# A change to a kernel

A Trainium2 kernel in raw Bass. Each change is traced through the code before it is run; then its result is given, and at the end why.

## The inputs

The reference program's inputs, by name, type and shape:

~~~text
L0_attn_hidden_states: float32 [4, 512, 512]
L0_attn_q_weight: float32 [512, 512]
L0_attn_q_scale: float32 [512]
L0_attn_k_weight: float32 [128, 512]
L0_attn_k_scale: float32 [128]
L0_attn_v_weight: float32 [128, 512]
L0_attn_v_scale: float32 [128]
L0_attn_o_weight: float32 [512, 512]
L0_attn_o_scale: float32 [512]
L0_ffn_w1: float32 [1792, 512]
L0_ffn_mean_w1: float32 [1792, 512]
L0_ffn_w2: float32 [512, 1792]
L0_ffn_mean_w2: float32 [512, 1792]
L0_ffn_w3: float32 [1792, 512]
L0_ffn_mean_w3: float32 [1792, 512]
~~~

## The kernel

This version passes the check below. Parts that the changes do not touch are left out, as marked.

~~~python
import numpy as np
import concourse.bass as bass
from concourse import mybir
from contextlib import ExitStack
FP32 = mybir.dt.float32
FP32R = mybir.dt.float32r
BF16 = mybir.dt.bfloat16
I32 = mybir.dt.int32
ALU = mybir.AluOpType
ACT = mybir.ActivationFunctionType
AX = mybir.AxisListType
P = 128
BATCH, SEQ, HID = 4, 512, 512
HEADS, KV_HEADS = 32, 8
HEAD_DIM = HID // HEADS
REP = HEADS // KV_HEADS
GROUPS = BATCH * KV_HEADS
INTER = 1792
KT = HID // P
TT = SEQ // P
NT = BATCH * TT
IT = INTER // P
QT, KTILE, VTILE, OT = 0, 4, 5, 6
WTILES = 10
# ... lines 25 to 27 left out
GUARD = 1e6
# ... lines 29 to 31 left out
def positive(eng, sem, value):
    if not isinstance(value, int) or value > 0:
        eng.wait_ge(sem, value)
def settle(eng):
    eng.nop(nofuse=True)
class Chain:
    def __init__(self, eng, sem):
        self.eng, self.sem, self.base, self.k, self.saved = eng, sem, 0, 0, 0
    def link(self, ins):
        ins.then_inc(self.sem, 1)
        self.k += 1
        self.eng.wait_ge(self.sem, self.base + self.k)
    def enter(self, i, per):
        self.saved, self.per = self.base + self.k, per
        self.base, self.k = self.saved + i * per, 0
    def leave(self, times):
        assert self.k == self.per, (self.k, self.per)
        self.base, self.k = self.saved + times * self.per, 0
def decoder_layer(nc, x, q_w, q_s, k_w, k_s, v_w, v_s, o_w, o_s, w1, m1, w2, m2, w3, m3, out):
    ctx = ExitStack()
    def sem(name):
        return ctx.enter_context(nc.semaphore(name))
    def sems(name, n):
        return [sem(f"{name}{i}") for i in range(n)]
    def region(scope):
        return lambda name, shape, dt=FP32: scope.enter_context(nc.sbuf_tensor(name, shape, dt))
    q_dram = nc.dram_tensor("q_parts", [GROUPS, 2, HEAD_DIM, REP, SEQ], FP32, kind="Internal").ap()
    k_dram = nc.dram_tensor("k_stack", [GROUPS, 4 * HEAD_DIM, SEQ], FP32, kind="Internal").ap()
    fac_dram = nc.dram_tensor("factors", [2, WTILES, P], FP32, kind="Internal").ap()
    att_dram = nc.dram_tensor("attended", [GROUPS // 4, TT, P, 4 * 64], FP32, kind="Internal").ap()
    x1_dram = nc.dram_tensor("residual", [NT, P, HID], FP32, kind="Internal").ap()
    keep = region(ctx)
    ident = keep("ident", [P, P])
# ... lines 65 to 79 stand in the diff
        scl = sb("scl", [P, WTILES])
        wstat = sb("wstat", [P, 6, WTILES])
        stats = sb("stats", [P, NT, 6])
# ... lines 83 to 89 stand in the diff
        q_hi = sb("q_hi", [P, 5, SEQ], FP32R)
# ... lines 91 to 98 stand in the diff
        k_slot = [sb(f"k_slot{s}", [STACK, SEQ], FP32R) for s in range(4)]
        v_slot = [sb(f"v_slot{s}", [P, TT, 32]) for s in range(2)]
        probs = [sb(f"probs{s}", [P, REP, SEQ]) for s in range(2)]
        nmx = [sb(f"nmx{s}", [P, REP * TT]) for s in range(2)]
        shift = [sb(f"shift{s}", [REP * TT, 2, P], FP32R) for s in range(2)]
# ... lines 104 to 129 stand in the diff
        mn = [sb(f"mn{p}", [P, 3, HID]) for p in range(2)]
        sg = [sb(f"sg{p}", [P, 3, HID]) for p in range(2)]
        dsum = sb("dsum", [P, 3, IT])
        dtot = sb("dtot", [P, 3])
# ... lines 134 to 149 stand in the diff
    w_in = sems("w_in", 3)
    scl_in = sem("scl_in")
# ... lines 152 to 157 left out
    fac_in = sem("fac_in")
# ... lines 159 to 161 left out
    xn_ok = sems("xn_ok", 2)
    xT_ok = sems("xT_ok", 2)
    xh_ok = sems("xh_ok", 2)
    xl_ok = sems("xl_ok", 2)
# ... lines 166 to 169 left out
    ql_ok = sem("ql_ok")
    part_out = sems("part_out", 5)
# ... lines 172 to 179 stand in the diff
    vs_ok = sem("vs_ok")
    s_mm = sem("s_mm")
# ... lines 182 to 185 left out
    shift_in = sems("shift_in", 4)
# ... lines 187 to 190 left out
    uT_ok = sem("uT_ok")
    rec_ok = sem("rec_ok")
# ... lines 193 to 198 stand in the diff
    o_mm = sem("o_mm")
# ... lines 200 to 236 stand in the diff
    @block.sync
    def _(sp):
        for b in range(BATCH):
            sp.dma_start(x_sb[:, b * TT:(b + 1) * TT, :],
                         x[b].rearrange("(t p) c -> p t c", p=P)).then_inc(x_in[b], 16)
        sp.wait_ge(wstat_ok, 3)
# ... lines 243 to 251 stand in the diff
                for m in range(5):
                    for part, (src, ready) in enumerate(((q_hi, qh_ok), (q_lo, ql_ok))):
                        sp.wait_ge(ready, 5 * b + m + 1)
                        if m < 4:
                            for half_tile in range(2):
                                g = 8 * b + 2 * m + half_tile
                                dst = q_dram[bass.ds(g, 1), part].rearrange("o d j t -> (o j) d t")
                                rows = src[64 * half_tile:64 * half_tile + 64, m, :].bitcast(FP32)
                                sp.dma_start(dst, rows).then_inc(part_out[m], 16)
                        else:
                            for copy in range(2):
                                r = (2 * part + copy) * HEAD_DIM
                                dst = k_dram[bass.ds(8 * b, 8), r:r + HEAD_DIM, :]
                                sp.dma_start(dst, src[:, m, :].bitcast(FP32)).then_inc(part_out[m], 16)
        for m in range(5):
            sp.wait_ge(part_out[m], BATCH * 64)
        sp.wait_ge(v_ok, BATCH)
        sp.wait_ge(slot_init, 14)
        def load_group(g, s):
# ... lines 271 to 274 left out
            sp.dma_start(k_slot[s][0:SHIFT_ROW].bitcast(FP32),
                         k_dram[bass.ds(g, 1)].rearrange("o r t -> (o r) t")).then_inc(slot_in[s], 16)
        def load_shift(g, s):
            for part, ready in enumerate((sh_hi, sh_lo)):
                sp.wait_ge(ready, g + 1)
                sp.dma_start(q_slot[s][SHIFT_ROW + part:SHIFT_ROW + part + 1].bitcast(FP32).rearrange("o j (t c) -> o (j t) c", c=P),
                             shift[s % 2][:, part, :].bitcast(FP32)).then_inc(shift_in[s], 16)
        def store_att(i, s):
            sp.wait_ge(att_ok, 4 * i + s + 1)
# ... lines 284 to 288 left out
        def sp_steps(i, first=False, last=False):
            for s in range(4):
                g = 4 * i + s
                if not (last and s > 0):
                    positive(sp, t_mm, 16 * g)
# ... lines 294 to 296 left out
                if not (first and s == 0):
                    store_att(*((i, s - 1) if s else (i - 1, 3)))
        sp_steps(0, first=True)
        with sp.Fori(1, GROUPS // 4 - 1) as i:
            sp_steps(i)
        sp_steps(GROUPS // 4 - 1, last=True)
# ... lines 303 to 317 stand in the diff
                    e = 2 * i + p
                    sp.wait_ge(tile_done[p], 3 * (lap * (IT // 2) + i))
                    for k, (w, m) in enumerate(((w1, m1), (w3, m3))):
                        sp.dma_start(wn[p][:, k, :], w[bass.ds(e * P, P), :]).then_inc(wn_in[p], 16)
                        sp.dma_start(mn[p][:, k, :], m[bass.ds(e * P, P), :]).then_inc(wn_in[p], 16)
                    for w, dst in ((w2, wn), (m2, mn)):
# ... lines 324 to 338 stand in the diff
        pool.wait_ge(const_ok, 1)
        nc.gpsimd.affine_select(out=ident[:], in_=ident[:], compare_op=ALU.not_equal, fill=1.0, base=0,
                                pattern=[[-1, P]], channel_multiplier=1).then_inc(const_ok, 1)
        pool.wait_ge(const_ok, 2)
        nc.gpsimd.tensor_copy(ident16[:], ident[:]).then_inc(const_ok, 1)
# ... lines 344 to 346 left out
        pool.wait_ge(stat_ch, 2 * NT + 1)
# ... lines 348 to 356 left out
        pool.wait_ge(v_ok, BATCH)
        for m in range(5):
            pool.wait_ge(part_out[m], BATCH * 64)
# ... lines 360 to 364 left out
        def fill_values(g, s):
            settle(pool)
            nc.gpsimd.tensor_copy(v_slot[s][:, :, 0:HEAD_DIM],
                                  v_sb[:, bass.ds(g, 1), :, :].rearrange("p o t d -> p (o t) d")).then_inc(vs_ok, 1)
# ... lines 369 to 371 left out
        def pool_steps(base, first=False, last=False):
# ... lines 373 to 383 left out
                        fill_values(g + 1, (s + 1) % 2)
        pool_steps(0, first=True)
# ... lines 386 to 412 stand in the diff
        for src, t0, tiles in ((q_s, QT, 4), (k_s, KTILE, 1), (v_s, VTILE, 1), (o_s, OT, 4)):
            act.dma_start(scl[:, t0:t0 + tiles], src.rearrange("(t p) -> p t", p=P),
                          allow_slow_non_contiguous=True).then_inc(scl_in, 16)
        act.wait_ge(wstat_ok, 1)
        for m in range(WTILES):
# ... lines 418 to 420 left out
        with act.Fori(0, 2) as i:
            for p in range(2):
                b = 2 * i + p
                for kt in range(KT):
# ... lines 425 to 427 left out
                    nc.scalar.activation(xh[p][:, kt, :], BANK[kt], ACT.Copy).then_inc(xh_ok[p], 1)
# ... lines 429 to 436 left out
        act.wait_ge(v_ok, BATCH)
        def act_steps(base, first=False, last=False):
# ... lines 439 to 449 left out
        def copy_u(g):
            act.wait_ge(pv_mm, 4 * g + 4)
            positive(act, uT_ok, g)
            nc.scalar.activation(u_sb[:], BANK[6], ACT.Copy).then_inc(u_ok, 1)
        act_steps(0, first=True)
        with act.Fori(1, GROUPS // 4 - 1) as i:
            act_steps(4 * i)
        act_steps(GROUPS - 4, last=True)
# ... lines 458 to 472 stand in the diff
                act.wait_ge(wT_mm[p], 3 * i)
                nc.scalar.activation(sg[p][:], wn[p][:], ACT.Sign).then_inc(sg_ok[p], 1)
            for p in range(2):
                for k, dst in enumerate((w1T, w3T, w2T)):
# ... lines 477 to 502 stand in the diff
            dve.wait_ge(w_in[n], (16, 32, 16)[n])
            chain.link(v.tensor_reduce(wstat[:, 0, t0:t0 + tiles], w_nat[:, t0:t0 + tiles, :], AX.X, ALU.add,
                                       apply_absolute_value=True))
        chain.link(v.tensor_scalar(wstat[:, 1, :], wstat[:, 0, :], 1.0 / HID, 1e-8, ALU.mult, ALU.max))
        v.reciprocal(wstat[:, 2, :], wstat[:, 1, :]).then_inc(wstat_ok, 1)
        dve.wait_ge(scl_in, 64)
        chain.link(v.tensor_tensor(wstat[:, 5, :], wstat[:, 1, :], scl[:], ALU.mult))
        v.tensor_scalar(wstat[:, 3, :], wstat[:, 5, :], -FLT_MAX, FLT_MAX, ALU.max, ALU.min).then_inc(wstat_ok, 1)
        chain.link(v.tensor_scalar(wstat[:, 0, :], wstat[:, 5, :], 0.0, 0.0, ALU.mult, ALU.is_equal))
        v.tensor_scalar(wstat[:, 4, :], wstat[:, 0, :], -1.0, 1.0, ALU.mult, ALU.add).then_inc(wstat_ok, 1)
        for t in range(NT):
            dve.wait_ge(x_in[t // TT], 16)
            v.bn_stats(stats[:, t, :], x_sb[:, t, :]).then_inc(stat_ch, 1)
        for t in range(NT):
            dve.wait_ge(stat_ch, NT)
            v.bn_aggr(mv[:, t, :], stats[:, t, :]).then_inc(stat_ch, 1)
        dve.wait_ge(stat_ch, 2 * NT)
        v.tensor_scalar(ve[:], mv[:, :, 1], EPS, None, ALU.add).then_inc(stat_ch, 1)
        for m in range(WTILES):
            dve.wait_ge(sgnT_ok, m + 1)
            dst = signs[:, :, m * P:(m + 1) * P] if m < OT else signs_o[:, :, (m - OT) * P:(m - OT + 1) * P]
# ... lines 524 to 530 stand in the diff
                dve.wait_ge(xT_ok[p], 4 * i)
                v.tensor_scalar(xn[p][:, t, :], x_sb[:, bass.ds(tile, 1), :].rearrange("p o c -> p (o c)"),
# ... lines 533 to 539 stand in the diff
                for kt in range(KT):
                    dve.wait_ge(xh_ok[p], 4 * i + kt + 1)
                    v.tensor_tensor(xl[p][:, kt, :], BANK[kt], xh[p][:, kt, :].bitcast(FP32),
                                    ALU.subtract).then_inc(xl_ok[p], 1)
            for p in range(2):
                b = 2 * i + p
                for m in range(5):
# ... lines 547 to 551 left out
                    v.tensor_scalar(g_alt[:], y, GUARD, -GUARD, ALU.min, ALU.max)
                    chain.link(v.tensor_scalar(g_mask[:], y, wstat[:, 4, m:m + 1], 0.0, ALU.mult, ALU.is_equal))
                    settle(dve)
# ... lines 555 to 572 stand in the diff
                last.then_inc(v_ok, 1)
            chain.leave(2)
        for m in range(5):
            dve.wait_ge(part_out[m], BATCH * 64)
# ... lines 577 to 589 left out
        def split_shift(g, s, reused):
# ... lines 591 to 593 left out
            src = BANK[7][0:REP * TT, 0:P]
            v.tensor_scalar(shift[s % 2][:, 0, :], src, -SHIFT_MAX, SHIFT_MAX, ALU.max, ALU.min).then_inc(sh_hi, 1)
            dve.wait_ge(sh_hi, g + 1)
            v.scalar_tensor_tensor(shift[s % 2][:, 1, :], src, -SHIFT_MAX, shift[s % 2][:, 0, :].bitcast(FP32),
                                   ALU.max, ALU.subtract).then_inc(sh_lo, 1)
        def normalise(g, s, reused):
# ... lines 600 to 605 left out
            v.tensor_tensor(att[s % 2][:].rearrange("p t (j d) -> p (t j) d", d=HEAD_DIM), u[:, :, 0:HEAD_DIM],
                            u_rec[:].unsqueeze(2).to_broadcast([P, REP * TT, HEAD_DIM]), ALU.mult
                            ).then_inc(att_ok, 1)
        def dve_steps(i, first=False, last=False):
# ... lines 610 to 628 left out
        dve_steps(0, first=True)
        with dve.Fori(1, GROUPS // 4 - 1) as i:
            dve_steps(i)
        dve_steps(GROUPS // 4 - 1, last=True)
# ... lines 633 to 673 stand in the diff
                v.tensor_reduce(dsum[:, :, bass.ds(2 * i + p, 1)], wn[p][:], AX.X, ALU.add,
                                apply_absolute_value=True).then_inc(tile_done[p], 3)
        for p in range(2):
            dve.wait_ge(tile_done[p], 3 * (IT // 2))
        v.tensor_reduce(dtot[:], dsum[:], AX.X, ALU.add).then_inc(dtot_ok, 1)
        dve.wait_ge(ctot_mm, 1)
        v.tensor_scalar(coeff[:], BANK[7][:, 0:3], 1.0 / (INTER * HID), None, ALU.mult).then_inc(coeff_ok, 1)
        dve.wait_ge(coeff_ok, 1)
        with dve.Fori(0, IT // 2) as i:
            for p in range(2):
                dve.wait_ge(sg_ok[p], i + 1)
# ... lines 685 to 718 stand in the diff
            pe.wait_ge(sgn_ok, m + 1)
            positive(pe, signs_ok, m - 3)
            for kt in range(KT):
                last = tr(BANK[m % 4].bitcast(BF16)[:, kt * P:(kt + 1) * P], w_sgn[:, m, kt * P:(kt + 1) * P], ident16[:])
            last.then_inc(sgnT_ok, 1)
        pe.wait_ge(signs_ok, WTILES)
        with pe.Fori(0, 2) as i:
# ... lines 726 to 732 left out
            for p in range(2):
# ... lines 734 to 742 left out
                pe.wait_ge(vy_ok, b)
# ... lines 744 to 750 left out
        pe.wait_ge(v_ok, BATCH)
# ... lines 752 to 763 left out
        def transpose_maxima(g, s, before):
            pe.wait_ge(s_max, 8 * g + 8)
            positive(pe, att_ok, before)
            tr(BANK[7][0:REP * TT, 0:P], nmx[s % 2][:], ident[:]).then_inc(mT_ok, 1)
# ... lines 768 to 789 left out
        def pe_steps(i, first=False, last=False):
            for s in range(4):
                g = 4 * i + s
                for kt in range(TT):
# ... lines 794 to 804 left out
                    if kt == 2 and last and s == 3:
                        pe.wait_ge(att_ok, g - 1)
# ... lines 807 to 812 left out
        pe_steps(0, first=True)
        with pe.Fori(1, GROUPS // 4 - 1) as i:
            pe_steps(i)
        pe_steps(GROUPS // 4 - 1, last=True)
# ... lines 817 to 846 stand in the diff
                for k in range(3):
                    pe.wait_ge(tile_done[p], 3 * (IT // 2) + 3 * i + k + 1)
                    for t in range(TT):
                        last = tr(BANK[3 * p + k][:, t * P:(t + 1) * P], sg[p][:, k, t * P:(t + 1) * P], ident[:])
                    last.then_inc(wT_mm[p], 1)
        for p in range(2):
            pe.wait_ge(wT_ok[p], 3 * (IT // 2))
        pe.wait_ge(coeff_ok, 1)
        def three(o, lhs_hi, lhs_lo, rhs_hi, rhs_lo, first, final):
# ... lines 856 to 890 stand in the diff
        "L0_ffn_w1", "L0_ffn_mean_w1", "L0_ffn_w2", "L0_ffn_mean_w2", "L0_ffn_w3", "L0_ffn_mean_w3"]
_OUTS = [((BATCH, SEQ, HID), "float32")]
# ... lines 893 to 909 left out
~~~

## The check

Each version is built for the chip and then run in the instruction-level simulator with its race detector on. The run must end, and the outputs must be finite and agree with the reference within bounds. A version can fail by a data race, a semaphore race, a deadlock, NaN or inf, wrong values, a read of memory that it has not written, or a refusal by the build. The simulator fills memory that was never written with NaN and refuses most reads of bytes that still belong to an earlier tile.

## Change 1, to the kernel above

~~~diff
--- before.py
+++ after.py
@@ -65,15 +65,14 @@
     ident16 = keep("ident16", [P, P], BF16)
     half = keep("minus_half", [P, NT])
     ones = keep("ones", [P, P])
-    x2T = keep("x2T", [P, NT, SEQ])
+    signs_o = keep("signs_o", [P, KT, HID], FP32R)
+    fac_row = keep("fac_row", [P, 2, WTILES - VTILE, P])
     until_c = ExitStack()
     mid = region(until_c)
-    signs_o = mid("signs_o", [P, KT, HID], FP32R)
-    fac_row = mid("fac_row", [P, 2, WTILES, P])
-    x_sb = mid("x_sb", [P, NT, HID])
     v_sb = mid("v_sb", [P, GROUPS, TT, HEAD_DIM])
     with ExitStack() as scope:
         sb = region(scope)
+        x_sb = sb("x_sb", [P, NT, HID])
         w_nat = sb("w_nat", [P, WTILES, HID])
         w_sgn = sb("w_sgn", [P, WTILES, HID], BF16)
         signs = sb("signs_qkv", [P, KT, BIT_IN], FP32R)
@@ -83,7 +82,7 @@
         mv = sb("mv", [P, NT, 2])
         ve = sb("ve", [P, NT])
         rstd = sb("rstd", [P, NT])
-        xn = [x2T[:, TT * p:TT * p + TT, :] for p in range(2)]
+        xn = [sb(f"xn{p}", [P, TT, HID]) for p in range(2)]
         xh = [sb(f"xh{p}", [P, KT, SEQ], FP32R) for p in range(2)]
         xl = [sb(f"xl{p}", [P, KT, SEQ], FP32R) for p in range(2)]
         yq = [w_nat[:, 5 * p:5 * p + 5, :] for p in range(2)]
@@ -91,8 +90,7 @@
         q_lo = sb("q_lo", [P, 5, SEQ], FP32R)
         g_mask = sb("g_mask", [P, SEQ], I32)
         g_alt = sb("g_alt", [P, SEQ])
-        vy = x2T[:, 2 * TT, :].rearrange("p (t c) -> p t c", c=P)
-        vz = sb("vz", [P, TT, P])
+        vy = sb("vy", [P, TT, P])
     with ExitStack() as scope:
         sb = region(scope)
         q_slot = [sb(f"q_slot{s}", [STACK, REP, SEQ], FP32R) for s in range(4)]
@@ -104,26 +102,24 @@
         u_sb = sb("u_sb", [P, SEQ])
         u_rec = sb("u_rec", [P, REP * TT])
         att = [sb(f"att{s}", [P, TT, 64]) for s in range(2)]
-    with ExitStack() as scope:
-        sb = region(scope)
-        an = [sb(f"an{p}", [P, TT, HID]) for p in range(1)]
-        ah = [sb(f"ah{p}", [P, KT, SEQ], FP32R) for p in range(1)]
-        al = [sb(f"al{p}", [P, KT, SEQ], FP32R) for p in range(1)]
-        oy = [sb(f"oy{p}", [P, SEQ]) for p in range(1)]
-        o_mask = sb("o_mask", [P, SEQ], I32)
-        o_alt = sb("o_alt", [P, SEQ])
-        oz = sb("oz", [P, SEQ])
-        x1 = sb("x1", [P, TT, HID])
-        st2 = sb("st2", [P, TT, 6])
-        mv2 = sb("mv2", [P, TT, 2])
-        ve2 = sb("ve2", [P, TT])
-        rstd2 = sb("rstd2", [P, TT])
-        xn2 = sb("xn2", [P, TT, HID])
     until_c.close()
     late = region(ctx)
     w1T = late("w1T", [P, IT, HID])
     w3T = late("w3T", [P, IT, HID])
     w2T = late("w2T", [P, IT, HID])
+    fxh = late("fxh", [P, KT, SEQ], FP32R)
+    fxl = late("fxl", [P, KT, SEQ], FP32R)
+    an = late("an", [P, TT, HID])
+    ah = late("ah", [P, KT, SEQ], FP32R)
+    al = late("al", [P, KT, SEQ], FP32R)
+    x1 = late("x1", [P, TT, HID])
+    oy = late("oy", [P, SEQ])
+    o_mask = late("o_mask", [P, SEQ], I32)
+    o_alt = late("o_alt", [P, SEQ])
+    st2 = late("st2", [P, TT, 6])
+    mv2 = late("mv2", [P, TT, 2])
+    ve2 = late("ve2", [P, TT])
+    rstd2 = late("rstd2", [P, TT])
     with ExitStack() as scope:
         sb = region(scope)
         wn = [sb(f"wn{p}", [P, 3, HID]) for p in range(2)]
@@ -134,16 +130,14 @@
         coeff = sb("coeff", [P, 3])
     with ExitStack() as scope:
         sb = region(scope)
-        wh = [sb(f"wh{p}", [P, 3, HID], FP32R) for p in range(2)]
-        wl = [sb(f"wl{p}", [P, 3, HID], FP32R) for p in range(2)]
-        fxh = sb("fxh", [P, KT, SEQ], FP32R)
-        fxl = sb("fxl", [P, KT, SEQ], FP32R)
-        gate = [sb(f"gate{p}", [P, SEQ]) for p in range(2)]
-        hid = [sb(f"hid{p}", [P, SEQ]) for p in range(2)]
+        wh = [sb(f"wh{p}", [P, 2, HID], FP32R) for p in range(2)]
+        wl = [sb(f"wl{p}", [P, 2, HID], FP32R) for p in range(2)]
+        dh = [sb(f"dh{p}", [P, HID], FP32R) for p in range(2)]
+        dl = [sb(f"dl{p}", [P, HID], FP32R) for p in range(2)]
+        gate = sb("gate", [P, SEQ])
         hh = [sb(f"hh{p}", [P, SEQ], FP32R) for p in range(2)]
         hl = [sb(f"hl{p}", [P, SEQ], FP32R) for p in range(2)]
-        x1r = sb("x1r", [P, TT, HID])
-        ob = [sb(f"ob{p}", [P, HID]) for p in range(2)]
+        res = [sb(f"res{p}", [P, HID]) for p in range(2)]
     psum = ctx.enter_context(nc.psum_tensor("psum", [P, 8, 512], FP32))
     BANK = [psum[:, i, :] for i in range(8)]
     x_in = sems("x_in", BATCH)
@@ -172,8 +166,6 @@
     v_mm = sems("v_mm", 2)
     vy_ok = sem("vy_ok")
     v_ok = sem("v_ok")
-    def w_source(m):
-        return {0: q_w, 1: q_w, 2: q_w, 3: q_w, 4: k_w, 5: v_w}.get(m, o_w)
     slot_in = sems("slot_in", 4)
     cleared = sem("cleared")
     slot_init = sem("slot_init")
@@ -193,6 +185,7 @@
     att_ok = sem("att_ok")
     att_out = sems("att_out", 2)
     an_in = sem("an_in")
+    x_again = sem("x_again")
     aT_ok = sem("aT_ok")
     ah_ok = sem("ah_ok")
     al_ok = sem("al_ok")
@@ -200,37 +193,41 @@
     oy_ok = sem("oy_ok")
     x1_ok = sem("x1_ok")
     x1_out = sem("x1_out")
+    c_ch = sem("c_ch")
     ve2_ok = sem("ve2_ok")
     rstd2_ok = sem("rstd2_ok")
     xn2_ok = sem("xn2_ok")
     x2T_mm = sem("x2T_mm")
-    x2T_ok = sem("x2T_ok")
-    c_ch = sem("c_ch")
+    fxh_ok = sem("fxh_ok")
+    fxl_ok = sem("fxl_ok")
     wn_in = sems("wn_in", 2)
     d_ok = sems("d_ok", 2)
+    tile_done = sems("tile_done", 2)
     dtot_ok = sem("dtot_ok")
     ctot_mm = sem("ctot_mm")
     coeff_ok = sem("coeff_ok")
     sg_ok = sems("sg_ok", 2)
-    tile_done = sems("tile_done", 2)
     wT_mm = sems("wT_mm", 2)
     wT_ok = sems("wT_ok", 2)
-    fxh_ok = sem("fxh_ok")
-    fxl_ok = sem("fxl_ok")
-    wh_a = sems("wh_a", 2)
-    wh_p = sems("wh_p", 2)
-    wl_ok = sems("wl_ok", 2)
-    g_mm = sems("g_mm", 2)
-    u_mm = sems("u_mm", 2)
-    silu_ok = sems("silu_ok", 2)
-    h_ok = sems("h_ok", 2)
-    hh_ok = sems("hh_ok", 2)
-    hl_ok = sems("hl_ok", 2)
-    d_mm = sems("d_mm", 2)
-    x1r_in = sem("x1r_in")
-    ob_ok = sem("ob_ok")
+    wh_ok = sem("wh_ok")
+    wl_ok = sem("wl_ok")
+    dh_ok = sem("dh_ok")
+    dl_ok = sem("dl_ok")
+    g_mm = sem("g_mm")
+    u_mm = sem("u_mm")
+    silu_ok = sem("silu_ok")
+    h_ok = sem("h_ok")
+    hh_ok = sem("hh_ok")
+    hl_ok = sem("hl_ok")
+    d_mm = sem("d_mm")
+    res_in = sems("res_in", 2)
+    res_ok = sem("res_ok")
     out_done = sems("out_done", 2)
     LAST_G = GROUPS - 1
+    GATE, UP, DOWN = 0, 1, 2
+    NORM_BANK = (6, 7, GATE, UP)
+    NORM_STEP = KT + TT
+    CREDIT = 2
     S_AHEAD = 14
     S_USES = GROUPS * 8
     block = ctx.enter_context(nc.Block())
@@ -243,9 +240,10 @@
         sp.dma_start(fac_dram.rearrange("a w p -> p a w"), wstat[:, 3:5, :],
                      allow_slow_non_contiguous=True).then_inc(fac_out, 16)
         sp.wait_ge(fac_out, 16)
-        sp.dma_start(fac_row[:].rearrange("p a w c -> p (a w c)"),
-                     fac_dram.rearrange("a w p -> (a w p)").unsqueeze(0).to_broadcast([P, 2 * WTILES * P])
-                     ).then_inc(fac_in, 16)
+        for a in range(2):
+            sp.dma_start(fac_row[:, a].rearrange("p w c -> p (w c)"),
+                         fac_dram[a, VTILE:].rearrange("w p -> (w p)").unsqueeze(0).to_broadcast([P, (WTILES - VTILE) * P])
+                         ).then_inc(fac_in, 16)
         with sp.Fori(0, 2) as i:
             for p in range(2):
                 b = 2 * i + p
@@ -303,15 +301,18 @@
         store_att(GROUPS // 4 - 1, 3)
         for s in range(2):
             sp.wait_ge(att_out[s], 16 * GROUPS // 2)
-        with sp.Fori(0, BATCH) as b:
-            sp.wait_ge(aT_ok, 4 * b)
+        def load_batch(b):
+            settle(sp)
             for part in range(2):
-                sp.dma_start(an[0][:, :, 256 * part:256 * part + 256],
+                sp.dma_start(an[:, :, 256 * part:256 * part + 256],
                              att_dram[bass.ds(2 * b + part, 1)].rearrange("o t p c -> (o p) t c")).then_inc(an_in, 16)
+            sp.dma_start(x1[:], x[bass.ds(b, 1)].rearrange("o (t p) c -> (o p) t c", p=P)).then_inc(x_again, 16)
+        def store_residual(b):
             sp.wait_ge(x1_ok, 4 * (b + 1))
+            settle(sp)
             sp.dma_start(x1_dram[bass.ds(4 * b, 4)].rearrange("t p c -> p t c"), x1[:]).then_inc(x1_out, 16)
-        sp.wait_ge(x2T_ok, NT)
-        sp.wait_ge(x1_out, 16 * BATCH)
+        load_batch(0)
+        store_residual(0)
         with sp.Fori(0, 2) as lap:
             with sp.Fori(0, IT // 2) as i:
                 for p in range(2):
@@ -324,15 +325,40 @@
                         sp.dma_start(dst[p][:, 2, :].rearrange("p (t c) -> p t c", c=P),
                                      w[:, bass.ds(e * P, P)].rearrange("(t p) c -> p t c", p=P)
                                      ).then_inc(wn_in[p], 16)
-        with sp.Fori(0, BATCH) as b:
-            sp.wait_ge(ob_ok, 4 * b)
-            sp.dma_start(x1r[:], x1_dram[bass.ds(4 * b, 4)].rearrange("t p c -> p t c")).then_inc(x1r_in, 16)
+        def finish_batch(b):
+            def load_res(t):
+                settle(sp)
+                sp.dma_start(res[t % 2][:], x1_dram[bass.ds(4 * b + t, 1)].rearrange("o p c -> (o p) c")
+                             ).then_inc(res_in[t % 2], 16)
+            sp.wait_ge(x1_out, 16 * (b + 1))
+            settle(sp)
+            load_res(0)
+            load_res(1)
             for t in range(TT):
-                sp.wait_ge(ob_ok, 4 * b + t + 1)
+                sp.wait_ge(res_ok, 4 * b + t + 1)
+                settle(sp)
                 sp.dma_start(out[bass.ds(b, 1), t * P:(t + 1) * P, :].rearrange("o p c -> (o p) c"),
-                             ob[t % 2][:]).then_inc(out_done[t % 2], 16)
+                             res[t % 2][:]).then_inc(out_done[t % 2], 16)
+                if t < 2:
+                    sp.wait_ge(out_done[t % 2], 32 * b + 16)
+                    load_res(t + 2)
         for p in range(2):
-            sp.wait_ge(out_done[p], 16 * NT // 2)
+            sp.wait_ge(wT_mm[p], 3 * (IT // 2))
+        with sp.Fori(0, BATCH - 1) as b:
+            sp.wait_ge(x2T_mm, 4 * (b + 1))
+            settle(sp)
+            sp.wait_ge(x1_out, 16 * (b + 1))
+            settle(sp)
+            sp.wait_ge(xn2_ok, 4 * (b + 1))
+            load_batch(b + 1)
+            store_residual(b + 1)
+            finish_batch(b)
+            for p in range(2):
+                sp.wait_ge(out_done[p], 32 * (b + 1))
+                settle(sp)
+        finish_batch(BATCH - 1)
+        for p in range(2):
+            sp.wait_ge(out_done[p], 32 * BATCH)
     @block.gpsimd
     def _(pool):
         nc.gpsimd.memset(ident[:], 0.0).then_inc(const_ok, 1)
@@ -386,27 +412,36 @@
         with pool.Fori(1, GROUPS // 4 - 1) as i:
             pool_steps(4 * i)
         pool_steps(GROUPS - 4, last=True)
-        with pool.Fori(0, BATCH) as b:
+        def norm_factor(b):
             pool.wait_ge(ve2_ok, b + 1)
             nc.gpsimd.tensor_tensor(rstd2[:], ve2[:], half[:, 0:TT], ALU.pow).then_inc(rstd2_ok, 1)
+        norm_factor(0)
         with pool.Fori(0, 2) as lap:
             with pool.Fori(0, IT // 2) as i:
                 for p in range(2):
                     use = lap * (IT // 2) + i
                     pool.wait_ge(wn_in[p], 96 * (use + 1))
                     nc.gpsimd.tensor_tensor(wn[p][:], wn[p][:], mn[p][:], ALU.subtract).then_inc(d_ok[p], 1)
-        with pool.Fori(0, BATCH) as b:
-            with pool.Fori(0, IT // 2) as i:
-                for p in range(2):
-                    use = (IT // 2) * b + i
-                    pool.wait_ge(d_mm[p], use)
-                    pool.wait_ge(wT_ok[0], 3 * (IT // 2))
-                    pool.wait_ge(wT_ok[1], 3 * (IT // 2))
-                    settle(pool)
-                    nc.gpsimd.tensor_copy(wh[p][:, 2, :], w2T[:, bass.ds(2 * i + p, 1), :].rearrange("p o c -> p (o c)")
-                                          ).then_inc(wh_p[p], 1)
+        def split_down(b, e, src, parity):
+            n = IT * b + e
+            pool.wait_ge(d_mm, CREDIT + n - 1)
+            settle(pool)
+            nc.gpsimd.tensor_copy(dh[parity][:], w2T[:, bass.ds(src, 1), :].rearrange("p o c -> p (o c)")
+                                  ).then_inc(dh_ok, 1)
+        for p in range(2):
+            pool.wait_ge(wT_ok[p], 3 * (IT // 2))
+        with pool.Fori(0, BATCH - 1) as b:
+            for e in range(NORM_STEP + 1):
+                split_down(b, e, e, e % 2)
+            norm_factor(b + 1)
+            for e in range(NORM_STEP + 1, IT):
+                split_down(b, e, e, e % 2)
+        with pool.Fori(0, IT // 2) as i:
+            for p in range(2):
+                split_down(BATCH - 1, 2 * i + p, 2 * i + p, p)
     @block.scalar
     def _(act):
+        act.nop(nofuse=True).then_inc(silu_ok, CREDIT)
         for n, (src, t0, tiles) in enumerate(((q_w, QT, 4), (k_w, KTILE, 1), (v_w, VTILE, 1), (o_w, OT, 4))):
             act.dma_start(w_nat[:, t0:t0 + tiles, :], src.rearrange("(t p) c -> p t c", p=P)
                           ).then_inc(w_in[(0, 1, 1, 2)[n]], 16)
@@ -458,15 +493,18 @@
         copy_u(LAST_G)
         act.wait_ge(att_out[0], 16 * GROUPS // 2)
         act.wait_ge(att_out[1], 16 * GROUPS // 2)
-        with act.Fori(0, BATCH) as b:
-            for kt in range(KT):
-                act.wait_ge(aT_ok, 4 * b + kt + 1)
-                act.wait_ge(o_mm, 4 * b)
-                nc.scalar.activation(ah[0][:, kt, :], BANK[kt], ACT.Copy).then_inc(ah_ok, 1)
-            for kt in range(KT):
-                act.wait_ge(x2T_mm, 4 * b + kt + 1)
-                nc.scalar.activation(x2T[:, bass.ds(4 * b + kt, 1), :].rearrange("p o c -> p (o c)"), BANK[kt],
-                                     ACT.Copy).then_inc(x2T_ok, 1)
+        def hi_attended(b, kt):
+            act.wait_ge(aT_ok, 4 * b + kt + 1)
+            positive(act, o_mm, 4 * b)
+            nc.scalar.activation(ah[:, kt, :], BANK[6 + kt % 2], ACT.Copy).then_inc(ah_ok, 1)
+        def hi_norm(b, kt):
+            act.wait_ge(x2T_mm, 4 * b + kt + 1)
+            positive(act, u_mm, IT * b)
+            nc.scalar.activation(fxh[:, kt, :], BANK[NORM_BANK[kt]], ACT.Copy).then_inc(fxh_ok, 1)
+        for kt in range(KT):
+            hi_attended(0, kt)
+        for kt in range(KT):
+            hi_norm(0, kt)
         with act.Fori(0, IT // 2) as i:
             for p in range(2):
                 act.wait_ge(d_ok[p], IT // 2 + i + 1)
@@ -477,26 +515,43 @@
                     act.wait_ge(wT_mm[p], 3 * i + k + 1)
                     nc.scalar.activation(dst[:, bass.ds(2 * i + p, 1), :].rearrange("p o c -> p (o c)"),
                                          BANK[3 * p + k], ACT.Copy).then_inc(wT_ok[p], 1)
-        with act.Fori(0, BATCH) as b:
+        def hi_gate_up(n, src, parity):
+            if n is not None:
+                act.wait_ge(u_mm, n - 1)
+            for k, w in enumerate((w1T, w3T)):
+                nc.scalar.activation(wh[parity][:, k, :], w[:, bass.ds(src, 1), :].rearrange("p o c -> p (o c)"),
+                                     ACT.Copy).then_inc(wh_ok, 1)
+        def act_tile(b, e, nxt, p):
+            n = IT * b + e
+            act.wait_ge(g_mm, n + 1)
+            act.wait_ge(hl_ok, CREDIT + n)
+            nc.scalar.activation(gate[:], BANK[GATE], ACT.Silu).then_inc(silu_ok, 1)
+            act.wait_ge(h_ok, CREDIT + n + 1)
+            act.wait_ge(d_mm, CREDIT + n - 1)
+            nc.scalar.activation(hh[p][:], gate[:], ACT.Copy).then_inc(hh_ok, 1)
+            if nxt is not None:
+                hi_gate_up(n + 2, nxt, p)
+        for p in range(2):
+            act.wait_ge(wT_ok[p], 3 * (IT // 2))
+        for p in range(2):
+            hi_gate_up(None, p, p)
+        with act.Fori(0, BATCH - 1) as b:
+            for e in range(IT):
+                act_tile(b, e, (e + 2) % IT, e % 2)
+                if e < KT:
+                    hi_attended(b + 1, e)
             for kt in range(KT):
-                act.wait_ge(u_mm[0], (IT // 2) * b)
-                act.wait_ge(u_mm[1], (IT // 2) * b)
-                nc.scalar.activation(fxh[:, kt, :], x2T[:, bass.ds(4 * b + kt, 1), :].rearrange("p o c -> p (o c)"),
-                                     ACT.Copy).then_inc(fxh_ok, 1)
-            with act.Fori(0, IT // 2) as i:
-                for p in range(2):
-                    use = (IT // 2) * b + i
-                    act.wait_ge(d_mm[p], use)
-                    for k, src in enumerate((w1T, w3T)):
-                        nc.scalar.activation(wh[p][:, k, :], src[:, bass.ds(2 * i + p, 1), :].rearrange("p o c -> p (o c)"),
-                                             ACT.Copy).then_inc(wh_a[p], 1)
-                    act.wait_ge(g_mm[p], use + 1)
-                    act.wait_ge(h_ok[p], use)
-                    nc.scalar.activation(gate[p][:], BANK[p], ACT.Silu).then_inc(silu_ok[p], 1)
-                    act.wait_ge(h_ok[p], use + 1)
-                    nc.scalar.activation(hh[p][:], hid[p][:], ACT.Copy).then_inc(hh_ok[p], 1)
+                hi_norm(b + 1, kt)
+        with act.Fori(0, IT // 2 - 1) as i:
+            for p in range(2):
+                act_tile(BATCH - 1, 2 * i + p, 2 * i + p + 2, p)
+        for e in range(IT - 2, IT):
+            act_tile(BATCH - 1, e, None, e % 2)
     @block.vector
     def _(dve):
+        dve.nop(nofuse=True).then_inc(h_ok, CREDIT)
+        dve.nop(nofuse=True).then_inc(hl_ok, CREDIT)
+        dve.nop(nofuse=True).then_inc(res_ok, CREDIT)
         v = nc.vector
         chain = Chain(dve, dve_ch)
         for n, (t0, tiles) in enumerate(((QT, 4), (KTILE, 2), (OT, 4))):
@@ -524,7 +579,7 @@
             src = BANK[m % 4].bitcast(BF16)[:, 0:HID].rearrange("p (t c) -> p t c", c=P)
             v.tensor_copy(dst, src).then_inc(signs_ok, 1)
         dve.wait_ge(rstd_ok, 1)
-        dve.wait_ge(fac_in, 16)
+        dve.wait_ge(fac_in, 32)
         def norm(i, p):
             for t in range(TT):
                 tile = 4 * (2 * i + p) + t
@@ -533,7 +588,7 @@
                                 mv[:, bass.ds(tile, 1), 0:1].rearrange("p o c -> p (o c)"),
                                 rstd[:, bass.ds(tile, 1)], ALU.subtract, ALU.mult).then_inc(xn_ok[p], 1)
         with dve.Fori(0, 2) as i:
-            chain.enter(i, 2 * (5 + 3))
+            chain.enter(i, 2 * (5 + 2))
             for p in range(2):
                 norm(i, p)
             for p in range(2):
@@ -555,18 +610,17 @@
                     v.copy_predicated(g_alt[:], g_mask[:], y).then_inc(yg_ok, 1)
                     dve.wait_ge(qh_ok, 5 * b + m + 1)
                     v.tensor_tensor(q_lo[:, m, :], g_alt[:], q_hi[:, m, :].bitcast(FP32), ALU.subtract).then_inc(ql_ok, 1)
-                row = [fac_row[:, a, VTILE, :].unsqueeze(1).to_broadcast([P, TT, P]) for a in range(2)]
+                row = [fac_row[:, a, 0, :].unsqueeze(1).to_broadcast([P, TT, P]) for a in range(2)]
                 alt = g_alt[:].rearrange("p (t c) -> p t c", c=P)
                 mask = g_mask[:].rearrange("p (t c) -> p t c", c=P)
                 dve.wait_ge(v_mm[p], i + 1)
-                v.tensor_tensor(vy, BANK[7].rearrange("p (t c) -> p t c", c=P), row[0], ALU.mult).then_inc(vy_ok, 1)
+                v.tensor_tensor(vy[:], BANK[7].rearrange("p (t c) -> p t c", c=P), row[0], ALU.mult).then_inc(vy_ok, 1)
                 dve.wait_ge(vy_ok, b + 1)
                 dve.wait_ge(ql_ok, 5 * (b + 1))
-                v.tensor_scalar(alt, vy, GUARD, -GUARD, ALU.min, ALU.max)
-                chain.link(v.tensor_tensor(vz[:], vy, row[1], ALU.mult))
-                chain.link(v.tensor_scalar(mask, vz[:], 0.0, None, ALU.is_equal))
+                v.tensor_scalar(alt, vy[:], GUARD, -GUARD, ALU.min, ALU.max)
+                chain.link(v.scalar_tensor_tensor(mask, vy[:], 0.0, row[1], ALU.mult, ALU.is_equal))
                 settle(dve)
-                chain.link(v.copy_predicated(alt, mask, vy))
+                chain.link(v.copy_predicated(alt, mask, vy[:]))
                 for kv in range(KV_HEADS):
                     last = v.tensor_copy(v_sb[:, bass.ds(8 * b + kv, 1), :, :].rearrange("p o t d -> p (o t) d"),
                                          alt[:, :, kv * HEAD_DIM:(kv + 1) * HEAD_DIM])
@@ -633,41 +687,50 @@
         normalise(LAST_G, 3, 16 * (GROUPS // 2 - 1))
         for p in range(2):
             dve.wait_ge(att_out[p], 16 * GROUPS // 2)
-        with dve.Fori(0, BATCH) as b:
-            chain.enter(b, TT * 7 + 1)
-            for kt in range(KT):
-                dve.wait_ge(ah_ok, 4 * b + kt + 1)
-                v.tensor_tensor(al[0][:, kt, :], BANK[kt], ah[0][:, kt, :].bitcast(FP32), ALU.subtract
-                                ).then_inc(al_ok, 1)
-            row = [fac_row[:, a, OT:OT + 4, :].rearrange("p t c -> p (t c)") for a in range(2)]
-            for t in range(TT):
-                y = oy[0][:]
-                dve.wait_ge(o_mm, 4 * b + t + 1)
-                v.tensor_tensor(y, BANK[4 + t % 2], row[0], ALU.mult).then_inc(oy_ok, 1)
-                dve.wait_ge(oy_ok, 4 * b + t + 1)
-                chain.link(v.tensor_tensor(o_alt[:], y, y, ALU.is_equal))
-                chain.link(v.scalar_tensor_tensor(o_alt[:], o_alt[:], GUARD, y, ALU.mult, ALU.min))
-                chain.link(v.tensor_scalar(o_alt[:], o_alt[:], -GUARD, None, ALU.max))
-                chain.link(v.tensor_tensor(oz[:], y, row[1], ALU.mult))
-                chain.link(v.tensor_scalar(o_mask[:], oz[:], 0.0, None, ALU.is_equal))
-                settle(dve)
-                chain.link(v.copy_predicated(o_alt[:], o_mask[:], y))
-                dve.wait_ge(x1_out, 16 * b)
-                v.tensor_tensor(x1[:, t, :], x_sb[:, bass.ds(4 * b + t, 1), :].rearrange("p o c -> p (o c)"),
-                                o_alt[:], ALU.add).then_inc(x1_ok, 1)
-                dve.wait_ge(x1_ok, 4 * b + t + 1)
-                chain.link(v.bn_stats(st2[:, t, :], x1[:, t, :]))
+        def lo_attended(b, kt):
+            dve.wait_ge(ah_ok, 4 * b + kt + 1)
+            v.tensor_tensor(al[:, kt, :], BANK[6 + kt % 2], ah[:, kt, :].bitcast(FP32), ALU.subtract).then_inc(al_ok, 1)
+        def lo_norm(b, kt):
+            dve.wait_ge(fxh_ok, 4 * b + kt + 1)
+            v.tensor_tensor(fxl[:, kt, :], BANK[NORM_BANK[kt]], fxh[:, kt, :].bitcast(FP32), ALU.subtract
+                            ).then_inc(fxl_ok, 1)
+        def residual(b, t, chain):
+            row = [fac_row[:, a, OT - VTILE:OT - VTILE + KT, :].rearrange("p t c -> p (t c)") for a in range(2)]
+            y = oy[:]
+            dve.wait_ge(o_mm, 4 * b + t + 1)
+            v.tensor_tensor(y, BANK[6 + t % 2], row[0], ALU.mult).then_inc(oy_ok, 1)
+            dve.wait_ge(oy_ok, 4 * b + t + 1)
+            chain.link(v.tensor_tensor(o_alt[:], y, y, ALU.is_equal))
+            chain.link(v.scalar_tensor_tensor(o_alt[:], o_alt[:], GUARD, y, ALU.mult, ALU.min))
+            v.tensor_scalar(o_alt[:], o_alt[:], -GUARD, None, ALU.max)
+            chain.link(v.scalar_tensor_tensor(o_mask[:], y, 0.0, row[1], ALU.mult, ALU.is_equal))
+            settle(dve)
+            chain.link(v.copy_predicated(o_alt[:], o_mask[:], y))
+            if t == 0:
+                dve.wait_ge(x_again, 16 * (b + 1))
+            v.tensor_tensor(x1[:, t, :], x1[:, t, :], o_alt[:], ALU.add).then_inc(x1_ok, 1)
+            dve.wait_ge(x1_ok, 4 * b + t + 1)
+            chain.link(v.bn_stats(st2[:, t, :], x1[:, t, :]))
+        def second_norm(b, chain):
             settle(dve)
             for t in range(TT):
                 last = v.bn_aggr(mv2[:, t, :], st2[:, t, :])
             chain.link(last)
             v.tensor_scalar(ve2[:], mv2[:, :, 1], EPS, None, ALU.add).then_inc(ve2_ok, 1)
             dve.wait_ge(rstd2_ok, b + 1)
-            dve.wait_ge(x2T_mm, 4 * b)
+            dve.wait_ge(aT_ok, 4 * (b + 1))
             for t in range(TT):
-                v.tensor_scalar(xn2[:, t, :], x1[:, t, :], mv2[:, t, 0:1], rstd2[:, t:t + 1],
+                v.tensor_scalar(an[:, t, :], x1[:, t, :], mv2[:, t, 0:1], rstd2[:, t:t + 1],
                                 ALU.subtract, ALU.mult).then_inc(xn2_ok, 1)
-            chain.leave(BATCH)
+        per_batch = TT * 5 + 1
+        c_chain = Chain(dve, c_ch)
+        for kt in range(KT):
+            lo_attended(0, kt)
+        for t in range(TT):
+            residual(0, t, c_chain)
+        second_norm(0, c_chain)
+        for kt in range(KT):
+            lo_norm(0, kt)
         with dve.Fori(0, IT // 2) as i:
             for p in range(2):
                 dve.wait_ge(d_ok[p], i + 1)
@@ -685,34 +748,53 @@
                 for k in range(3):
                     v.scalar_tensor_tensor(sg[p][:, k, :], sg[p][:, k, :], coeff[:, k:k + 1], mn[p][:, k, :],
                                            ALU.mult, ALU.add).then_inc(tile_done[p], 1)
-        with dve.Fori(0, BATCH) as b:
+        def lo_gate_up(done, src, parity):
+            for k, w in enumerate((w1T, w3T)):
+                dve.wait_ge(wh_ok, done + k + 1)
+                v.tensor_tensor(wl[parity][:, k, :], w[:, bass.ds(src, 1), :].rearrange("p o c -> p (o c)"),
+                                wh[parity][:, k, :].bitcast(FP32), ALU.subtract).then_inc(wl_ok, 1)
+        def dve_tile(b, e, src, nxt, p):
+            n = IT * b + e
+            dve.wait_ge(silu_ok, CREDIT + n + 1)
+            dve.wait_ge(u_mm, n + 1)
+            v.tensor_tensor(gate[:], gate[:], BANK[UP], ALU.mult).then_inc(h_ok, 1)
+            dve.wait_ge(hh_ok, n + 1)
+            v.tensor_tensor(hl[p][:], gate[:], hh[p][:].bitcast(FP32), ALU.subtract).then_inc(hl_ok, 1)
+            dve.wait_ge(dh_ok, n + 1)
+            v.tensor_tensor(dl[p][:], w2T[:, bass.ds(src, 1), :].rearrange("p o c -> p (o c)"),
+                            dh[p][:].bitcast(FP32), ALU.subtract).then_inc(dl_ok, 1)
+            if nxt is not None:
+                lo_gate_up(2 * (n + 2), nxt, p)
+        def results(b):
+            dve.wait_ge(d_mm, CREDIT + IT * (b + 1))
+            for t in range(TT):
+                dve.wait_ge(res_in[t % 2], 32 * b + 16 * (t // 2 + 1))
+                v.tensor_tensor(res[t % 2][:], BANK[DOWN + t], res[t % 2][:], ALU.add).then_inc(res_ok, 1)
+        for p in range(2):
+            lo_gate_up(2 * p, p, p)
+        with dve.Fori(0, BATCH - 1) as b:
+            c_chain.enter(b, per_batch)
+            for e in range(IT):
+                dve_tile(b, e, e, (e + 2) % IT, e % 2)
+                if e < KT:
+                    lo_attended(b + 1, e)
+                elif e < KT + TT:
+                    residual(b + 1, e - KT, c_chain)
+                elif e == NORM_STEP:
+                    second_norm(b + 1, c_chain)
             for kt in range(KT):
-                dve.wait_ge(fxh_ok, 4 * b + kt + 1)
-                v.tensor_tensor(fxl[:, kt, :], x2T[:, bass.ds(4 * b + kt, 1), :].rearrange("p o c -> p (o c)"),
-                                fxh[:, kt, :].bitcast(FP32), ALU.subtract).then_inc(fxl_ok, 1)
-            with dve.Fori(0, IT // 2) as i:
-                for p in range(2):
-                    use = (IT // 2) * b + i
-                    for k, src in enumerate((w1T, w3T, w2T)):
-                        if k < 2:
-                            dve.wait_ge(wh_a[p], 2 * use + k + 1)
-                        else:
-                            dve.wait_ge(wh_p[p], use + 1)
-                        v.tensor_tensor(wl[p][:, k, :], src[:, bass.ds(2 * i + p, 1), :].rearrange("p o c -> p (o c)"),
-                                        wh[p][:, k, :].bitcast(FP32), ALU.subtract).then_inc(wl_ok[p], 1)
-                    dve.wait_ge(silu_ok[p], use + 1)
-                    dve.wait_ge(u_mm[p], use + 1)
-                    dve.wait_ge(hh_ok[p], use)
-                    v.tensor_tensor(hid[p][:], gate[p][:], BANK[2 + p], ALU.mult).then_inc(h_ok[p], 1)
-                    dve.wait_ge(hh_ok[p], use + 1)
-                    v.tensor_tensor(hl[p][:], hid[p][:], hh[p][:].bitcast(FP32), ALU.subtract).then_inc(hl_ok[p], 1)
-            for t in range(TT):
-                dve.wait_ge(d_mm[1], (IT // 2) * (b + 1))
-                dve.wait_ge(x1r_in, 16 * (b + 1))
-                dve.wait_ge(out_done[t % 2], 16 * (2 * b + t // 2))
-                v.tensor_tensor(ob[t % 2][:], BANK[4 + t], x1r[:, t, :], ALU.add).then_inc(ob_ok, 1)
+                lo_norm(b + 1, kt)
+            results(b)
+            c_chain.leave(BATCH - 1)
+        with dve.Fori(0, IT // 2 - 1) as i:
+            for p in range(2):
+                dve_tile(BATCH - 1, 2 * i + p, 2 * i + p, 2 * i + p + 2, p)
+        for e in range(IT - 2, IT):
+            dve_tile(BATCH - 1, e, e, None, e % 2)
+        results(BATCH - 1)
     @block.tensor
     def _(pe):
+        pe.nop(nofuse=True).then_inc(d_mm, CREDIT)
         mm, tr = nc.tensor.matmul, nc.tensor.transpose
         pe.wait_ge(const_ok, 5)
         for m in range(WTILES):
@@ -817,30 +899,45 @@
         weigh_values(LAST_G, 3, TT - 1)
         pe.wait_ge(att_ok, LAST_G)
         transpose_values(LAST_G, GROUPS)
-        with pe.Fori(0, BATCH) as b:
-            pe.wait_ge(an_in, 32 * (b + 1))
-            pe.wait_ge(x2T_ok, 4 * b)
-            pe.wait_ge(att_ok, GROUPS)
+        def transpose_attended(b, kt):
+            if kt == 0:
+                pe.wait_ge(an_in, 32 * (b + 1))
+                positive(pe, fxl_ok, 4 * b)
+            if kt >= 2:
+                pe.wait_ge(al_ok, 4 * b + kt - 1)
+            for t in range(TT):
+                last = tr(BANK[6 + kt % 2][:, t * P:(t + 1) * P], an[:, t, kt * P:(kt + 1) * P], ident[:])
+            last.then_inc(aT_ok, 1)
+        def project(b, t):
+            if t == 0:
+                pe.wait_ge(al_ok, 4 * (b + 1))
+            if t >= 2:
+                pe.wait_ge(oy_ok, 4 * b + t - 1)
             for kt in range(KT):
-                for t in range(TT):
-                    last = tr(BANK[kt][:, t * P:(t + 1) * P], an[0][:, t, kt * P:(kt + 1) * P], ident[:])
-                last.then_inc(aT_ok, 1)
-            pe.wait_ge(al_ok, 4 * (b + 1))
+                mm(BANK[6 + t % 2], ah[:, kt, t * P:(t + 1) * P], signs_o[:, kt, :], start=(kt == 0), stop=False)
+                last = mm(BANK[6 + t % 2], al[:, kt, t * P:(t + 1) * P], signs_o[:, kt, :],
+                          start=False, stop=(kt == KT - 1))
+            last.then_inc(o_mm, 1)
+        def transpose_norm(b, kt):
+            if kt == 0:
+                pe.wait_ge(xn2_ok, 4 * (b + 1))
+                pe.wait_ge(oy_ok, 4 * (b + 1))
+            if kt >= 2:
+                if not isinstance(b, int):
+                    pe.wait_ge((silu_ok, h_ok)[kt - 2], CREDIT + IT * b)
             for t in range(TT):
-                pe.wait_ge(oy_ok, 4 * b + max(t - 1, 0))
-                for kt in range(KT):
-                    mm(BANK[4 + t % 2], ah[0][:, kt, t * P:(t + 1) * P], signs_o[:, kt, :], start=(kt == 0), stop=False)
-                    last = mm(BANK[4 + t % 2], al[0][:, kt, t * P:(t + 1) * P], signs_o[:, kt, :],
-                              start=False, stop=(kt == KT - 1))
-                last.then_inc(o_mm, 1)
-            pe.wait_ge(xn2_ok, 4 * (b + 1))
-            for kt in range(KT):
-                for t in range(TT):
-                    last = tr(BANK[kt][:, t * P:(t + 1) * P], xn2[:, t, kt * P:(kt + 1) * P], ident[:])
-                last.then_inc(x2T_mm, 1)
+                last = tr(BANK[NORM_BANK[kt]][:, t * P:(t + 1) * P], an[:, t, kt * P:(kt + 1) * P], ident[:])
+            last.then_inc(x2T_mm, 1)
+        pe.wait_ge(att_ok, GROUPS)
+        for kt in range(KT):
+            transpose_attended(0, kt)
+        for t in range(TT):
+            project(0, t)
+        for kt in range(KT):
+            transpose_norm(0, kt)
         pe.wait_ge(dtot_ok, 1)
         mm(BANK[7][:, 0:3], ones[:], dtot[:], start=True, stop=True).then_inc(ctot_mm, 1)
-        pe.wait_ge(x2T_ok, NT)
+        pe.wait_ge(fxl_ok, KT)
         with pe.Fori(0, IT // 2) as i:
             for p in range(2):
                 pe.wait_ge(wT_ok[p], 3 * i)
@@ -856,35 +953,51 @@
             mm(o, lhs_hi, rhs_hi, start=first, stop=False)
             mm(o, lhs_hi, rhs_lo, start=False, stop=False)
             return mm(o, lhs_lo, rhs_hi, start=False, stop=final)
-        def gate_up(p, use):
-            for k, (b0, ok, done) in enumerate(((0, silu_ok, g_mm), (2, h_ok, u_mm))):
-                pe.wait_ge(wl_ok[p], 3 * use + k + 1)
-                pe.wait_ge(ok[p], use)
+        def gate_up(n, p, start=None):
+            for k, (bank, used, done) in enumerate(((GATE, silu_ok, g_mm), (UP, h_ok, u_mm))):
+                pe.wait_ge(wl_ok, 2 * n + k + 1)
+                pe.wait_ge(used, CREDIT + n)
                 for kt in range(KT):
                     c = slice(kt * P, (kt + 1) * P)
-                    last = three(BANK[b0 + p], wh[p][:, k, c], wl[p][:, k, c], fxh[:, kt, :], fxl[:, kt, :],
+                    last = three(BANK[bank], wh[p][:, k, c], wl[p][:, k, c], fxh[:, kt, :], fxl[:, kt, :],
                                  kt == 0, kt == KT - 1)
-                last.then_inc(done[p], 1)
-        def down(p, use, first, final):
-            pe.wait_ge(wl_ok[p], 3 * use + 3)
-            pe.wait_ge(hl_ok[p], use + 1)
+                last.then_inc(done, 1)
+        def down(n, p, first, final):
+            pe.wait_ge(dl_ok, n + 1)
+            pe.wait_ge(hl_ok, CREDIT + n + 1)
             for t in range(TT):
                 c = slice(t * P, (t + 1) * P)
-                last = three(BANK[4 + t], hh[p][:, c], hl[p][:, c], wh[p][:, 2, :], wl[p][:, 2, :], first, final)
-            last.then_inc(d_mm[p], 1)
-        with pe.Fori(0, BATCH) as b:
+                last = three(BANK[DOWN + t], hh[p][:, c], hl[p][:, c], dh[p][:], dl[p][:], first, final)
+            last.then_inc(d_mm, 1)
+        with pe.Fori(0, BATCH - 1) as b:
             pe.wait_ge(fxl_ok, 4 * (b + 1))
-            gate_up(0, (IT // 2) * b)
-            gate_up(1, (IT // 2) * b)
-            pe.wait_ge(ob_ok, 4 * b)
-            down(0, (IT // 2) * b, True, False)
-            with pe.Fori(1, IT // 2) as i:
-                use = (IT // 2) * b + i
-                gate_up(0, use)
-                down(1, use - 1, False, False)
-                gate_up(1, use)
-                down(0, use, False, False)
-            down(1, (IT // 2) * (b + 1) - 1, False, True)
+            for e in range(IT):
+                gate_up(IT * b + e, e % 2)
+                if e == 1:
+                    pe.wait_ge(res_ok, CREDIT + 4 * b)
+                if e > 0:
+                    down(IT * b + e - 1, (e - 1) % 2, e == 1, False)
+                if e < KT:
+                    transpose_attended(b + 1, e)
+                elif e < KT + TT:
+                    project(b + 1, e - KT)
+                elif e == IT - 2:
+                    for kt in range(2):
+                        transpose_norm(b + 1, kt)
+            for kt in range(2, KT):
+                transpose_norm(b + 1, kt)
+            down(IT * (b + 1) - 1, 1, False, True)
+        n = IT * (BATCH - 1)
+        pe.wait_ge(fxl_ok, 4 * BATCH)
+        gate_up(n, 0)
+        gate_up(n + 1, 1)
+        pe.wait_ge(res_ok, CREDIT + 4 * (BATCH - 1))
+        down(n, 0, True, False)
+        with pe.Fori(1, IT // 2) as i:
+            for p in range(2):
+                gate_up(n + 2 * i + p, p)
+                down(n + 2 * i + p - 1, 1 - p, False, False)
+        down(IT * BATCH - 1, 1, False, True)
     ctx.close()
 _INS = ["L0_attn_hidden_states", "L0_attn_q_weight", "L0_attn_q_scale", "L0_attn_k_weight", "L0_attn_k_scale",
         "L0_attn_v_weight", "L0_attn_v_scale", "L0_attn_o_weight", "L0_attn_o_scale",
~~~

### Trace

1. Hunks in order.
- Allocation: `signs_o` and `fac_row` (now five tiles) go to `keep`; `x_sb`, `xn`, `vy` become phase-one tiles; `x2T`, `vz`, `oz`, `xn2` and `x1r` go.
- `late` gains `fxh`, `fxl`, `an`, `ah`, `al`, `x1`, `oy` and the small statistics; the last scope gets `wh`, `wl`, `dh`, `dl`, `gate`, `hh`, `hl`, `res`.
- Semaphores: `x_again`, `dh_ok`, `dl_ok`, `res_in`, `res_ok` are new; several pairs become single. Constants: `GATE, UP, DOWN = 0, 1, 2`, `NORM_BANK`, `CREDIT = 2`.
- sync: two `fac_row` DMAs; `load_batch`, `store_residual`, `finish_batch`.
- gpsimd: `norm_factor`, `split_down`.
- scalar: credit on `silu_ok`; `hi_attended`, `hi_norm`, `hi_gate_up`, `act_tile`.
- vector: credits on `h_ok`, `hl_ok`, `res_ok`; the fused mask; `residual`, `second_norm`, `dve_tile`, `results`.
- tensor: credit on `d_mm`; projection and second norm interleaved with the feed-forward tiles.

2. Space per partition. `keep` is 512+256+64+512+8192+5120 = 14656 bytes. Phase one adds `v_sb` 8192 and about 152500, near 175300 in all. `late` is 3·28672 + 16384 + 8192 + 16384 + 8192 + 6144 + 160 = 141472; with `keep`, 156128. The last scope adds 38912, giving 195040. The Trainium skill (SBUF) gives about 208 KiB usable, 212992 bytes, so it fits with about 17.5 KiB left.

3. `fac_row`. Two DMAs add 16 each and vector waits `fac_in, 32`. Index 0 is now VTILE, and `OT - VTILE` = 1 selects 1:5. All five tiles are filled before use. Closed.

4. Mask change. `(y*0.0) == row[1]` replaces `(y*row[1]) == 0`. Row 1 is 0 for a finite scale, so both say "y finite". With row 1 equal to 1 the new mask is 0 even at y = 0, where the clamped value is also 0. Links per tile fall from 5+3 to 5+2, matching `chain.enter(i, 2 * (5 + 2))`. In `residual` there are five links, plus one in `second_norm`: 4·5+1 = 21 = `per_batch`.

5. Prologue, batch 0. Could the shared banks 6 and 7 collide? Transpose kt=2 waits `al_ok` 1, set after scalar and then vector read bank 6. `project(0,0)` waits `al_ok` 4; `project(0,2)` waits `oy_ok` 1. `transpose_norm(0,0)` waits `oy_ok` 4 and `xn2_ok` 4. The reuse of `an` for the normalised rows waits `aT_ok` 4. `ctot_mm` writes bank 7 after `dtot_ok`, which follows `lo_norm(0,1)` on vector's strict FIFO queue. Closed.

6. Reused bytes. `wh`, `wl`, `dh`, `dl`, `gate`, `hh`, `hl`, `res` lie over `wn`, `mn`, `sg`, `dsum`. Scalar and gpsimd wait both `wT_ok` at 21; sync waits both `wT_mm` at 21; these follow the last readings of `wn`, `mn` and `sg`. Vector writes only after `wh_ok`. Closed.

7. Feed-forward tile n, with credits. `gate_up` waits `silu_ok` and `h_ok` at 2+n: for n=0 the credit satisfies it, for n=1 one real increment is needed, for n=55 fifty-five. `act_tile` waits `hl_ok` at 2+n before overwriting `gate`, so `hl` of n-1 has been computed. It waits `d_mm` at 2+n-1, so down n-2 has released `hh[p]`; gpsimd has the same wait for `dh`. For n=0 that is 1, below the credit. `hi_gate_up(n+2)` waits `u_mm` n+1, which frees `wh[p]`; vector waited `u_mm` n+1 before rewriting `wl[p]`. All of these include CREDIT consistently.

8. Interleaving in batch 0 (preparing 1). Sync waits `x2T_mm` 4, `x1_out` 16, `xn2_ok` 4, then loads `an` and `x1` anew. PE transposes them at e=0..3 in banks 6 and 7, projects at e=4..7, and vector runs `second_norm` at e=8. Gpsimd has split tiles 0..8 by then and waits `ve2_ok` 2, so neither blocks the other. `transpose_norm(1,2)` and `(1,3)` take banks 0 and 1 after `silu_ok` and `h_ok` reach 16. Scalar's `hi_norm` waits `u_mm` 14. `down` 13 then needs `dl_ok` 14, produced by `dve_tile(13)` before `lo_norm`. No cycle appears.

9. `finish_batch(0)`. Does the store of `res` wait for the addition? The increments of `res_ok` are `dve.nop(nofuse=True).then_inc(res_ok, CREDIT)` at the start, then one per t in `results`. So the additions of batch b bring it to 2+4b+t+1. PE uses that offset: `pe.wait_ge(res_ok, CREDIT + 4 * b)`. Sync does not: `sp.wait_ge(res_ok, 4 * b + t + 1)`.

10. By hand, b=0. Sync issues `load_res(0)` and `load_res(1)`, which add to `res_in[0]` and `res_in[1]`. At t=0 the wait is `res_ok >= 1`, and the value is already 2. It passes at once. The next instruction is the DMA `out[...] <- res[0]`. Sync has no wait on `res_in` anywhere, so nothing orders this read after the load's write of `res[0]`, nor after vector's addition.

11. Could queue order save the load-to-store pair? Both are issued by sync. The Trainium skill (DMA: Bandwidth & Descriptors) states that a DMA reading bytes an earlier DMA writes can see stale data even on the same engine and queue, and that only the completion semaphore orders them. `settle(sp)` is a nop and waits for no DMA. The suspicion stands.

12. Could `results(0)` have run by then anyway? Sync reaches this place after `x1_ok` 8, at vector's e=7, whereas `results(0)` comes after e=13 and itself needs `res_in`. The first store therefore precedes the addition. At t=0 sync then waits `out_done[0]` 16 and issues `load_res(2)` over `res[0]`, which vector has not yet used; at t=1 the wait is 2, also already met. At t=2 the wait is 3, met after vector's first addition only.

13. A consequence: `res_in[0]` can receive the second load's 16 before vector has used the rows of the first load. That second load comes only after the store of step 10 has completed, so it is later than the unordered read. Later batches repeat the fault: b=1, t=0 waits 5, while batch 0 leaves 6.

14. Forecast. Space, masks, bank sharing, tile credits and liveness close. The deciding fault is the missing offset in sync's `res_ok` wait: the store of `res[0]` is unordered with the load that fills it and with vector's write. It is present on every schedule and met in batch 0. Stored results would also lack the down projection, but the unordered accesses to `res[0]` come first, so a data race is expected.

Verdict before the run: it fails with a data race (chance of passing: 3 in 100).

### Result

The version failed with a data race.

~~~text
RaceCondition: Single-core race (core 0)
READ(res0) without proper synchronization with prior op WRITE(res0) that updates res_in0 to 16, but this READ only waited on res_in0 >= 0. Both are SDMA packets (numbered per (queue, engine) ring, over the whole run, in the order their producers registered them): prior is packets on HWDGE queue of SP (qSPDynamicHW) engines 0,1,2,3,4,5,6,7,8,9,10,11,12,13,14,15 (#455 on engine 0); current is packets on HWDGE queue of SP (qSPDynamicHW) engines 0,1,2,3,4,5,6,7,8,9,10,11,12,13,14,15 (#457 on engine 0): same ring (engine 0), but no packet from #455 up to (not including) #457 carries DMB, and a bit  [cut]
Prior Instruction I-677 :  SP DMACopy out=[dt.float32@res0_set:[[512, 128], [1, 512]], R64[SP_bcreg0_lo:SP_bcreg0_hi]] in=[dt.float32@residual_set:R[SP_tmp_675][[512, 128], [1, 512]], R64[SP_bcreg0_lo:SP_bcreg0_hi]] queue=qSPDynamicHW mode=Copy oob_is_err=True cce_op=AluOpType.bypass single_packet=False ant_dge_precooked=True  update:S[res_in0]+=16
Current Instruction I-692 :  SP DMACopy out=[dt.float32@out_0_dram_set:R[SP_tmp_690][[512, 128], [1, 512]], R64[SP_bcreg1_lo:SP_bcreg1_hi]] in=[dt.float32@res0_set:[[512, 128], [1, 512]], R64[SP_bcreg1_lo:SP_bcreg1_hi]] queue=qSPDynamicHW mode=Copy oob_is_err=True cce_op=AluOpType.bypass single_packet=False ant_dge_precooked=True  update:S[out_done0]+=16
~~~

## Trying a fix

Steps 9 and 10 found it: the WRITE is I-677, `load_res(0)`, raising `res_in0` to 16; the READ is I-692, the store from `res0`, with `res_in0 >= 0`. Sync's wait must count the `CREDIT` of 2, so that vector's addition orders both DMAs.

~~~diff
--- before.py
+++ after.py
@@ -336,5 +336,5 @@
             load_res(1)
             for t in range(TT):
-                sp.wait_ge(res_ok, 4 * b + t + 1)
+                sp.wait_ge(res_ok, CREDIT + 4 * b + t + 1)
                 settle(sp)
                 sp.dma_start(out[bass.ds(b, 1), t * P:(t + 1) * P, :].rearrange("o p c -> (o p) c"),
~~~

For batch 0 sync now waits for 3, 4, 5 and 6, so each store follows its addition, which itself waited on `res_in`. The later waits become stricter, so the risk is a deadlock: `results(0)` needs only loads 0 and 1 to start, and loads 2 and 3 follow stores 0 and 1, so no cycle appears. The other credited waits agree; a fault hidden in later batches remains possible but unlikely. Chance of passing: 90 in 100.

The patched version passed the check.

The run confirms that the offset in sync's `res_ok` wait clears the reported race and that no other fault stops the simulated kernel; the patched version was not run on a chip. The patch cures the fault and adds only the order that storing the sum needs. It gives up no part of the change: the early stores and reloads were themselves wrong. The printed code shows no other credited wait without its offset.

## Why change 1 failed

Where a semaphore starts with a credit and each event adds one, a wait orders the k-th event only if its count is at least the credit plus k. That is arithmetic from the code. The Trainium skill's DMA page adds that one queue does not order a DMA's read after an earlier DMA's write of the same bytes; the wait on the earlier DMA's completion semaphore does.

Before the change `ob_ok` had no credit, so sync's `4 * b + t + 1` counted real additions, and `x1r` and `ob` were separate tiles.

A chip could store stale bytes, and at t=0 and t=1 even a landed load would probably be stored without the down projection, since the additions come after tile 13 (not run).

The trace in hindsight. Step 10 decided it, with steps 9 and 11, and these hold, except that `settle(sp)` stands between step 10's wait and its DMA, which orders nothing here. Five side remarks are inexact. Step 4's 5+3 and 5+2 links are counted per batch, not per tile. Step 7's "All of these include CREDIT" does not hold for the `u_mm` waits, which carry no offset and need none because `u_mm` starts at 0. In step 8 PE transposes only `an`; `x1` is loaded for the residual addition. Step 12's "therefore precedes" is likely, but no wait puts the first store before the addition. Step 14's missing down projection fits the stores at t=0 and t=1; those at t=2 and t=3 follow the batch's first two additions, which may have been made on the reloaded rows. Step 2's phase-one sum, "about 152500", rests on `BIT_IN`, whose value is left out; 768 columns for `signs` give 152472. The patched version, which changes only the `res_ok` wait, settles the space, mask, bank-sharing, tile-credit and liveness doubts of steps 2 to 8 for the build and simulator. The early `load_res(2)` of steps 12 and 13 is a consequence of the same line, and the patched version does not have it.

To carry over. When a change gives a semaphore an initial credit, list every wait on it on all engines and compute its first value with the offset; a consumer's wait that lacks the offset is met too early by the whole credit, and the first such waits order nothing.
